# A change to a kernel

A Trainium2 kernel in raw Bass. Each change is traced through the code before it is run; then its result is given, and at the end why.

## The inputs

From the reference program:

~~~python
kernel_name = 'mk_flamingo_gated_d1_seqx_r8_34ac9a'
~~~

The reference program's inputs, by name, type and shape:

~~~text
x: float32 [16, 128, 256]
ctx_2048: float32 [16, 128, 256]
g_xattn: float32 [1]
g_ffn: float32 [1]
L0_xattn_ssm_kernel: float32 [16, 256]
L0_xattn_D: float32 [16]
L0_ffn_w_norm: float32 [256]
L0_ffn_w_router: float32 [256, 32]
L0_ffn_w_gate: float32 [32, 256, 176]
L0_ffn_w_up: float32 [32, 256, 176]
L0_ffn_w_down: float32 [32, 176, 256]
L0_ffn_sw_gate: float32 [256, 704]
L0_ffn_sw_up: float32 [256, 704]
L0_ffn_sw_down: float32 [704, 256]
L0_ffn_w_shared_gate: float32 [256, 1]
~~~

## The kernel

This version passes the check below. Parts that the changes do not touch are left out, as marked.

~~~python
from contextlib import ExitStack
import concourse.bass as bass
from concourse import mybir
F32 = mybir.dt.float32
F32R = mybir.dt.float32r
BF16 = mybir.dt.bfloat16
U32 = mybir.dt.uint32
ALU = mybir.AluOpType
ACT = mybir.ActivationFunctionType
AX = mybir.AxisListType
P = 128
B, S, L = 16, 128, 256
HD = 8
H = S // HD
G, GB = 4, 4
NP_ = H // 2
E, K, F = 32, 4, 176
FC = F // 2
CAP = 128
FS = 704
NF = FS // P
FR = FS - NF * P
NJ = NF + 1
ROW = L + E + 1
NR = E + 1
U = 8
ACCR = B * S + CAP
KPAD = 384
KVR = 8
HPARTS = 4
TILES_AT = [[4, 5], [6], [7, 8], [9], [10, 11], [12], [13, 14], [15]]
FAR = 1.0e6
LN_EPS, RMS_EPS = 1e-5, 1e-6
def flamingo_block(nc, x, ctx_in, g_xattn, g_ffn, ssm_kernel, ssm_D, w_norm, w_router, w_gate, w_up,
                   w_down, sw_gate, sw_up, sw_down, w_shared_gate, out):
    scratch_k = nc.dram_tensor("kernel_padded", [H, KPAD], F32).ap()
    buf = nc.dram_tensor("dispatched", [E * CAP, ROW], F32).ap()
    accs = [nc.dram_tensor(f"expert_sum{i}", [ACCR, L], F32).ap() for i in range(2)]
    with ExitStack() as stack:
        def sb(name, shape, dt=F32):
            return stack.enter_context(nc.sbuf_tensor(name, shape, dt))
        def ps(name, shape):
            return stack.enter_context(nc.psum_tensor(name, shape, F32))
        def sem(name):
            return stack.enter_context(nc.semaphore(name))
        x_sb = sb("x_sb", [P, B, L])
        KT, QT, TTN, KVN = 4096, 4096, H * L, KVR * 2 * GB * 2 * 48
        WGU, WD = 2 * 2 * F, 2 * L
        e_sizes = [U * WGU, U * WD, U * ROW, 2 * 2 * CAP, 2 * F, 2 * F, 2 * 2 * CAP, U * L]
        arena = sb("arena", [P, max(KT + QT + TTN + KVN, sum(e_sizes))])
        kT = arena[:, 0:KT].rearrange("m (g p e i) -> m g p e i", g=G, p=NP_, i=HD)
        qT = arena[:, KT:KT + QT].rearrange("l (g p e i) -> l g p e i", g=G, p=NP_, i=HD)
        TT = arena[:, KT + QT:KT + QT + TTN].rearrange("m (h l) -> m h l", h=H)
        o_kv = KT + QT + TTN
        kv = arena[:, o_kv:o_kv + KVN].rearrange("m (p e n) -> m p e n", p=KVR, n=48)
        e_parts, at = [], 0
        for n in e_sizes:
            e_parts.append(arena[:, at:at + n])
            at += n
        wgu = e_parts[0].rearrange("p (e c f) -> p e c f", e=U, c=2)
        wd = e_parts[1].rearrange("p (e c f) -> p e c f", e=U, c=2)
        xe = e_parts[2].rearrange("p (e r) -> p e r", e=U)
        xeT = e_parts[3].rearrange("p (e c n) -> p e c n", e=2, c=2)
        sge = e_parts[4].rearrange("p (e f) -> p e f", e=2)
        ae = e_parts[5].rearrange("p (e f) -> p e f", e=2)
        aeT = e_parts[6][0:FC].rearrange("p (e c n) -> p e c n", e=2, c=2)
        ye = e_parts[7].rearrange("p (e l) -> p e l", e=U)
        sum0 = arena[:, 0:B * L].rearrange("p (i b l) -> p i b l", i=2 * G, b=2)
        ctx_st = sb("ctx_st", [P, GB, L])
        q_st = sb("q_st", [P, GB, L])
        Z = sb("Z", [P, 2, 16, HD, HD])
        oT = sb("oT", [P, 2 * GB, S])
        LO, HI = 0, 1
        def split(name, shape, more=0):
            with nc.sbuf_tensor(name + "_raw", [P, shape[0] * shape[1] + more], F32) as raw:
                pass
            low = sb(name + "_low", [P] + shape, F32R)
            high = sb(name + "_high", [P] + shape, F32R)
            return raw, (low, high)
        xnT = [sb("xnT_" + n, [P, 2, GB * S], F32R) for n in ("low", "high")]
        raw, act = split("act", [NJ, GB * S], H * L - NJ * GB * S)
        act_raw = raw[:, 0:NJ * GB * S].rearrange("p (j n) -> p j n", j=NJ)
        hankel = raw[:, 0:H * L].rearrange("m (h l) -> m h l", l=L)
        sum1 = raw[:, 0:B * L].rearrange("p (i b l) -> p i b l", i=2 * G, b=2)
        rows = sb("rows", [P, GB, ROW])
        silu_s = ctx_st[:, 0:2].rearrange("p a l -> p (a l)")
        lgT = ctx_st[:, 2:4].rearrange("p a l -> p (a l)")
        raw, swgu = split("swgu", [2, 2 * FS])
        swgu_raw = raw[:].rearrange("p (c f) -> p c f", c=2)
        raw, swd = split("swd", [NJ, L])
        swd_raw = raw[:].rearrange("p (j l) -> p j l", j=NJ)
        raw, wr = split("wr", [2, P])
        wr_raw = raw[:].rearrange("p (c e) -> p c e", c=2)
        wsg = sb("wsg", [P, 2])
        wn = sb("wn", [P, 2])
        lg = sb("lg", [P, GB, NR])
        ident = sb("ident", [P, P])
# ... lines 98 to 107 left out
        neg_half = sb("neg_half", [P, B])
        zrow = sb("zrow", [P, ROW])
        st6 = sb("st6", [P, B, 6])
        mvq = sb("mvq", [P, B, 2])
# ... lines 112 to 127 left out
        M = sb("M", [P, GB, E], BF16)
# ... lines 129 to 135 left out
        def f32(ap):
            return ap.bitcast(F32)
        Y = ps("Y", [P, 4, 512])
        pg = ps("pg", [P, 512])
        pu = ps("pu", [P, 512])
        pd = ps("pd", [P, 2, L])
        pm = ps("pm", [P, 512])
        tbank = [pg[:], pu[:], pd[:].rearrange("p a l -> p (a l)"), pm[:]]
        Y0 = Y[:, 0:2, :].rearrange("p a (b l) -> p (a b) l", l=L)
        Y1 = Y[:, 2:4, :]
        names = """send_open wait_held ker_in gate_in wr_in wr_ready wn_in sw_in swd_in w_high w_low kpad_out buf_init acc_init
            out_done consts ident_ready kp_zero kp_ready z_ready tanh_done stats_ready rq_ready powed q_ready tr1_done
            k_evac q_evac flip_done tt_ready kv_ready conv_done y_used o_ready oT_done x1_ready base_coef
            base_ready xn_ready xn_tr xnT_high xnT_ready lgT_done lgT_ready lg_done topk_ready exp_done rows_ready m_ready
            rank_done dst_ready dispatched gate_done up_done silu_done act_ready act_high act_low down_done down_used dve_step pool_step
            e_tr e_xT e_gu e_silu e_act e_atr e_aT e_y e_yout fin_add sum1_added""".split()
        s = {n: sem(n) for n in names}
        x_sem = [sem(f"x_in{g}") for g in range(G)]
        ctx_sem = [sem(f"ctx_in{i}") for i in range(GB)]
        hankel_sem = [sem(f"hankel_in{i}") for i in range(HPARTS)]
        disp_sem = s["dispatched"]
        w_sem = [sem(f"w_in{i}") for i in range(U)]
        xe_sem = [sem(f"xe_in{i}") for i in range(U)]
        add_sem = [sem(f"added{i}") for i in range(2)]
        facc0 = [sem(f"sum0_in{i}") for i in range(2 * G)]
        facc1 = [sem(f"sum1_in{i}") for i in range(2 * G)]
        CREDIT = 2
        def done(e):
            return e + (CREDIT + 1)
        def free(e):
            return e + (CREDIT - 1)
        def s_done(n):
            return n + 2
        def s_free(n):
            return n + 1
        TAIL = 2
        def sum_of(u, last):
            return u % 2 if not last or u < U - TAIL else 0
        def added(k):
            return 16 * k + 16
# ... lines 176 to 178 left out
        def _(sp):
# ... lines 180 to 182 left out
            def load_x(g):
                sp.dma_start(x_sb[:, GB * g:GB * g + GB, :],
                             x[GB * g:GB * g + GB].rearrange("b s l -> s b l")).then_inc(x_sem[g], 16)
# ... lines 186 to 192 left out
            for i in range(HPARTS):
                h0, hn = i * H // HPARTS, H // HPARTS
                sp.dma_start(hankel[:, h0:h0 + hn, :],
                             bass.AP(scratch_k.tensor, scratch_k.offset + h0 * KPAD, [[1, P], [KPAD, hn], [1, L]])
                             ).then_inc(hankel_sem[i], 16)
            load_x(2)
# ... lines 199 to 202 left out
            sp.dma_start(wsg[:], w_shared_gate.rearrange("(p c) e -> p (c e)", c=2)).then_inc(s["wr_in"], 16)
            sp.dma_start(wn[:], w_norm.rearrange("(p c) -> p c", c=2)).then_inc(s["wn_in"], 16)
            for t in range(GB, B):
                sp.wait_ge(s["tr1_done"], t - GB + 1)
                sp.dma_start(ctx_st[:, t % GB, :], ctx_in[t]).then_inc(ctx_sem[t % GB], 16)
                if t == 2 * GB - 1:
                    for j, w in enumerate((sw_gate, sw_up)):
                        w = w.rearrange("(p c) f -> p c f", c=2)
                        rest = 2 * NF * P + j * FR
                        sp.dma_start(swgu_raw[:, :, j * NF * P:(j + 1) * NF * P], w[:, :, 0:NF * P]).then_inc(s["sw_in"], 16)
                        sp.dma_start(swgu_raw[:, :, rest:rest + FR], w[:, :, NF * P:]).then_inc(s["sw_in"], 16)
                    sp.dma_start(swd_raw[:, 0:NF, :], sw_down[0:NF * P, :].rearrange("(j p) l -> p j l", p=P)).then_inc(s["swd_in"], 16)
                    sp.dma_start(swd_raw[0:FR, NF, :], sw_down[NF * P:FS, :]).then_inc(s["swd_in"], 16)
            sp.wait_ge(s["z_ready"], 1)
            sp.dma_start(buf.rearrange("(e p) r -> p e r", p=P), zrow[:].rearrange("p (o r) -> p o r", o=1).broadcast_to([P, E, ROW])).then_inc(s["buf_init"], 16)
            for a in accs:
                sp.dma_start(a.rearrange("(n p) l -> p n l", p=P),
                             zrow[:, 0:L].rearrange("p (o r) -> p o r", o=1).broadcast_to([P, ACCR // P, L])).then_inc(s["acc_init"], 16)
            def weights(e, slot):
                sp.dma_start(wgu[:, slot, :, 0:F], w_gate[bass.ds(e, 1)].rearrange("o (p c) f -> p (o c) f", c=2)).then_inc(w_sem[slot], 16)
                sp.dma_start(wgu[:, slot, :, F:2 * F], w_up[bass.ds(e, 1)].rearrange("o (p c) f -> p (o c) f", c=2)).then_inc(w_sem[slot], 16)
                sp.dma_start(wd[0:FC, slot, :, :], w_down[bass.ds(e, 1)].rearrange("o (p c) f -> p (o c) f", c=2)).then_inc(w_sem[slot], 16)
            sp.wait_ge(s["conv_done"], NP_ * G)
            sp.wait_ge(s["o_ready"], NP_ * G)
            for e in range(U):
                weights(e, e)
            sp.wait_ge(disp_sem, 16 * GB * K * G)
            for e in range(U):
                sp.dma_start(xe[:, e, :], buf[e * CAP:(e + 1) * CAP, :]).then_inc(xe_sem[e], 16)
            with sp.Fori(1, E // U) as i:
                for u in range(U):
                    sp.wait_ge(s["e_y"], done(U * i + (u - U)))
                    weights(i * U + u, u)
                    sp.wait_ge(s["e_yout"], done(U * i + (u - U)))
                    sp.dma_start(xe[:, u, :], buf[bass.ds((i * U + u) * CAP, CAP), :]).then_inc(xe_sem[u], 16)
            sp.wait_ge(add_sem[1], added(ALL1))
            for i in range(2 * G):
# ... lines 240 to 243 left out
            for i in range(2 * G):
                sp.wait_ge(s["fin_add"], i + 1)
                sp.dma_start(out[2 * i:2 * i + 2].rearrange("b s l -> s b l"), x_sb[:, 2 * i:2 * i + 2, :]).then_inc(s["out_done"], 16)
            sp.wait_ge(s["out_done"], 16 * 2 * G)
        @block.gpsimd
        def _(pool):
            step = [0]
            def link(ins):
                step[0] += 1
                ins.then_inc(s["pool_step"], 1)
                pool.wait_ge(s["pool_step"], step[0])
            link(pool.memset(kp, 0.0))
            pool.sem_inc(s["kp_zero"], 1)
            link(pool.memset(ident[:], 0.0))
            link(pool.affine_select(out=ident[:], in_=ident[:], compare_op=ALU.not_equal, fill=1.0, base=0,
                                    pattern=[[-1, P]], channel_multiplier=1))
            pool.sem_inc(s["ident_ready"], 1)
            link(pool.memset(neg_half[:], -0.5))
            link(pool.memset(wr_raw[:, :, NR:], 0.0))
            last_slot = pool.to_reg(E * CAP - 1)
            last_row = pool.to_reg(ACCR - 1)
            def rsqrt(dst_, src_, sem_, n):
                pool.tensor_tensor(dst_, src_, neg_half[:, 0:n], ALU.pow).then_inc(sem_, 1)
# ... lines 267 to 271 left out
            def query_scales(g):
                pool.wait_ge(s["stats_ready"], g + 1)
                rsqrt(rq[:, GB * g:GB * g + GB], vq[:, GB * g:GB * g + GB], s["rq_ready"], GB)
# ... lines 275 to 287 left out
            def products(g, p):
                k = kT[:, bass.ds(g, 1), p].rearrange("m o e i -> m (o e) i")
                o = kv[:, p % KVR].rearrange("m e (a r t) -> m e a r t", a=3, r=4)
                for blk, (lo, hi) in enumerate(((0, 0), (0, 4), (4, 4))):
                    i0 = k[:, :, lo:lo + 4].rearrange("m e (r t) -> m e r t", t=1).broadcast_to([P, 16, 4, 4])
                    i1 = k[:, :, hi:hi + 4].rearrange("m e (t r) -> m e t r", t=1).broadcast_to([P, 16, 4, 4])
                    ins = pool.tensor_tensor(o[:, :, blk], i0, i1, ALU.mult)
                ins.then_inc(s["kv_ready"], 1)
# ... lines 296 to 301 left out
            def send(g):
                pool.wait_ge(s["dst_ready"], g + 1)
                pool.wait_ge(s["rows_ready"], g + 1)
                pool.sem_inc(s["send_open"], 1)
                for b in range(GB):
                    for k in range(K):
                        pool.indirect_dma_start(buf, bass.IndirectOffsetOnAxis(ap=dsu[:, b * K + k:b * K + k + 1], axis=0),
                                                rows[:, b, :], None, bounds_check=last_slot, oob_is_err=False
                                                ).then_inc(disp_sem, 16)
            def scales(g):
                pool.wait_ge(s["x1_ready"], g + 1)
                rsqrt(rs[:], vs[:], s["powed"], 2 * GB)
            def act_low(gs, js):
                for j in js:
                    w = min(P, FS - j * P)
                    pool.wait_ge(s["act_high"], NJ * gs + j + 1)
                    pool.tensor_tensor(act[LO][0:w, j, :], act_raw[0:w, j, :], f32(act[HI][0:w, j, :]), ALU.subtract
                                       ).then_inc(s["act_low"], 1)
            def next_products(g, first, end):
                for p in range(first, end):
                    pool.wait_ge(s["conv_done"], NP_ * g + p + 1)
                    products(g + 1, p)
            pool.wait_ge(s["k_evac"], 2 * GB)
            next_products(0, 0, NP_ // 2)
            def low(ready, low_, raw, high):
                pool.wait_ge(s["w_high"], ready)
                pool.tensor_tensor(low_, raw, f32(high), ALU.subtract).then_inc(s["w_low"], 1)
            low(1, wr[LO][:], wr_raw, wr[HI][:])
            scales(0)
            for c in range(2):
                low(c + 2, swgu[LO][:, c], swgu_raw[:, c], swgu[HI][:, c])
            low(4, swd[LO][:, 0:NF], swd_raw[:, 0:NF], swd[HI][:, 0:NF])
            low(5, swd[LO][0:FR, NF], swd_raw[0:FR, NF], swd[HI][0:FR, NF])
            pool.wait_ge(s["k_evac"], B)
            pool.wait_ge(s["buf_init"], 16)
            next_products(0, NP_ // 2, NP_)
            with pool.Fori(1, G - 1) as g:
                send(g - 1)
                next_products(g, 0, NP_ // 2)
                act_low(g - 1, range(2))
                scales(g)
                act_low(g - 1, range(2, NJ))
                next_products(g, NP_ // 2, NP_)
            send(G - 2)
            act_low(G - 2, range(2))
            scales(G - 1)
            act_low(G - 2, range(2, NJ))
            send(G - 1)
            pool.wait_ge(s["acc_init"], 32)
            def add(i, u, first=False, last=False):
                a = sum_of(u, last)
                k = U // 2 * i + u // 2
                if last and u >= U - TAIL:
                    k = U // 2 * i + u - (U - TAIL) // 2
                pool.wait_ge(s["e_yout"], done(U * i + u))
                if not first:
                    pool.wait_ge(add_sem[a], added(k - 1))
                pool.sem_inc(s["send_open"], 1)
                pool.indirect_dma_start(accs[a], bass.IndirectOffsetOnAxis(ap=ide[:, u:u + 1], axis=0),
                                        ye[:, u, :], None, compute_op=ALU.add, bounds_check=last_row
                                        ).then_inc(add_sem[a], 16)
            for u in range(U):
                add(0, u, first=u < 2)
            with pool.Fori(1, E // U - 1) as i:
                for u in range(U):
                    add(i, u)
            for u in range(U):
                add(E // U - 1, u, last=True)
        @block.scalar
        def _(act_e):
            def evac_inputs(t):
                g, b = t // GB, t % GB
                act_e.wait_ge(s["tr1_done"], t + 1)
                act_e.activation(kT[:, g].rearrange("m p (c b h) i -> m c p b (h i)", c=2, b=GB)[:, :, :, b],
                                 tbank[b][:, 0:2 * P].rearrange("m (c p r) -> m c p r", c=2, p=NP_), ACT.Copy
                                 ).then_inc(s["k_evac"], 1)
                act_e.activation(qT[:, g].rearrange("m p (h c b) i -> m c (p h) b i", c=2, b=GB)[:, :, :, b],
                                 tbank[b][:, 2 * P:4 * P].rearrange("m (c h i) -> m c h i", c=2, i=HD), ACT.Copy
                                 ).then_inc(s["q_evac"], 1)
            for t in range(GB):
                evac_inputs(t)
            for n in range(8):
                act_e.wait_ge(s["flip_done"], n + 1)
                act_e.activation(TT[:, 2 * n:2 * n + 2, :], Y[:, n % 4, :].rearrange("m (h l) -> m h l", h=2), ACT.Copy
                                 ).then_inc(s["tt_ready"], 1)
            act_e.wait_ge(s["wr_in"], 32)
            act_e.activation(wr_raw[:, :, E], wsg[:], ACT.Copy).then_inc(s["wr_ready"], 1)
            def silu_chunk(gs, j):
                act_e.wait_ge(s["gate_done"], NJ * gs + j + 1)
                act_e.wait_ge(s["act_ready"], s_free(NJ * gs + j))
                if j < NF:
                    ins = act_e.activation(silu_s[:], pg[:], ACT.Silu)
                else:
                    ins = act_e.activation(silu_s[P - FR:P, :], pg[0:FR, :], ACT.Silu)
                ins.then_inc(s["silu_done"], 1)
            def act_high(gs, j):
                w = min(P, FS - j * P)
                act_e.wait_ge(s["act_ready"], s_done(NJ * gs + j))
                act_e.activation(act[HI][0:w, j, :], act_raw[0:w, j, :], ACT.Copy).then_inc(s["act_high"], 1)
            def shared_parts(gs):
                for j in range(NJ):
                    silu_chunk(gs, j)
                    act_high(gs, j)
            def xn_parts(g):
                for c in range(2):
                    act_e.wait_ge(s["xn_tr"], 2 * g + c + 1)
                    act_e.activation(xnT[HI][:, c], Y1[:, c, :], ACT.Copy,
                                     scale=wn[:, c:c + 1]).then_inc(s["xnT_high"], 1)
                act_e.wait_ge(s["lgT_done"], g + 1)
                act_e.activation(lgT[:], pm[:], ACT.Copy).then_inc(s["lgT_ready"], 1)
            def base_rows(g):
                act_e.wait_ge(s["base_coef"], g + 1)
                for b in range(GB):
                    xb = x_sb[:, bass.ds(g * GB + b, 1), :].rearrange("p o l -> p (o l)")
                    ins = act_e.activation(xb, xb, ACT.Identity, bias=bb[:, b:b + 1], scale=ba[:, b:b + 1])
                ins.then_inc(s["base_ready"], 1)
            def exps(g):
                act_e.wait_ge(s["topk_ready"], g + 1)
                for b in range(GB):
                    act_e.activation(ex[:, b, :], lg[:, b, 0:E], ACT.Exp, bias=nmx[:, b:b + 1],
                                     accum_out=esum[:, b:b + 1])
                act_e.activation(ez[:], lg[:, :, E], ACT.Exp, scale=-1.0).then_inc(s["exp_done"], 1)
            act_e.wait_ge(s["wr_ready"], 1)
            act_e.activation(wr[HI][:], wr_raw, ACT.Copy).then_inc(s["w_high"], 1)
            for t in range(GB, B):
                evac_inputs(t)
            act_e.wait_ge(s["sw_in"], 64)
            for c in range(2):
                act_e.activation(swgu[HI][:, c], swgu_raw[:, c], ACT.Copy).then_inc(s["w_high"], 1)
            act_e.wait_ge(s["swd_in"], 32)
            act_e.activation(swd[HI][:, 0:NF], swd_raw[:, 0:NF], ACT.Copy).then_inc(s["w_high"], 1)
            act_e.activation(swd[HI][0:FR, NF], swd_raw[0:FR, NF], ACT.Copy).then_inc(s["w_high"], 1)
            act_e.sem_inc(s["silu_done"], 1)
            act_e.wait_ge(s["gate_in"], 32)
            act_e.activation(tg[:], gates[:], ACT.Tanh).then_inc(s["tanh_done"], 1)
            act_e.wait_ge(s["wn_in"], 16)
            xn_parts(0)
            base_rows(0)
            exps(0)
            with act_e.Fori(1, G) as g:
                shared_parts(g - 1)
                xn_parts(g)
                base_rows(g)
                exps(g)
            shared_parts(G - 1)
            def e_xT(e, u):
                act_e.wait_ge(s["e_tr"], e + 1)
                act_e.wait_ge(s["e_gu"], free(e))
                for c in range(2):
                    ins = act_e.activation(xeT[:, u % 2, c, :], Y[:, 2 + u % 2, c * P:(c + 1) * P], ACT.Copy,
                                           scale=wn[:, c:c + 1])
                ins.then_inc(s["e_xT"], 1)
            def e_step(i, u, last=False):
                if not last:
                    e_xT(U * i + (u + 1), u + 1)
                act_e.wait_ge(s["e_gu"], done(U * i + u))
                act_e.wait_ge(s["e_act"], free(U * i + u))
                act_e.activation(sge[:, u % 2, :], Y[:, u % 2, 0:F], ACT.Silu).then_inc(s["e_silu"], 1)
            act_e.sem_inc(s["e_xT"], CREDIT)
            e_xT(0, 0)
            with act_e.Fori(0, E // U - 1) as i:
                for u in range(U):
                    e_step(i, u)
            for u in range(U):
                e_step(E // U - 1, u, u == U - 1)
        @block.vector
        def _(dve):
            def chain(base):
                n = [0]
                def link(ins):
                    n[0] += 1
                    ins.then_inc(s["dve_step"], 1)
                    dve.wait_ge(s["dve_step"], base + n[0])
                link.n = n
                return link
            def x_tile(g, b):
                return x_sb[:, bass.ds(g * GB + b, 1), :].rearrange("p o l -> p (o l)")
            for n in ("act_ready", "down_used"):
                dve.sem_inc(s[n], 1)
            link0 = chain(0)
            dve.wait_ge(s["ker_in"], 32)
            dve.tensor_tensor(kp[:, P - 1:P], kp[:, P - 1:P], d_sb[:], ALU.add).then_inc(s["kp_ready"], 1)
            def q_stats(g):
                dve.wait_ge(x_sem[g], 16)
                for b in range(GB * g, GB * g + GB):
                    ins = dve.bn_stats(st6[:, b, :], x_sb[:, b, :])
                link0(ins)
                for b in range(GB * g, GB * g + GB):
                    ins = dve.bn_aggr(mvq[:, b, :], st6[:, b, :])
                link0(ins)
                dve.tensor_scalar(vq[:, GB * g:GB * g + GB], mvq[:, GB * g:GB * g + GB, 1], LN_EPS, None, ALU.add
                                  ).then_inc(s["stats_ready"], 1)
            def query(t):
                dve.wait_ge(s["rq_ready"], t // GB + 1)
                if t >= GB:
                    dve.wait_ge(s["tr1_done"], t - GB + 1)
                dve.tensor_scalar(q_st[:, t % GB, :], x_sb[:, t, :], mvq[:, t, 0:1], rq[:, t:t + 1],
                                  ALU.subtract, ALU.mult).then_inc(s["q_ready"], 1)
            q_stats(0)
            for t in range(GB):
# ... lines 502 to 507 left out
            n0 = link0.n[0]
            def mult(g, p):
                if p >= 2 or not (isinstance(g, int) and g == 0):
                    dve.wait_ge(s["o_ready"], NP_ * g + (p - 1))
# ... lines 512 to 524 left out
            def reduce(g, p):
                dve.wait_ge(s["y_used"], NP_ * g + p + 1)
                dve.tensor_reduce(oT[:, :, 2 * HD * p:2 * HD * (p + 1)].rearrange("l e (a j) -> l a e j", a=2),
                                  Z[:, p % 2].rearrange("l (a e) j t -> l a e j t", a=2), AX.X, ALU.add).then_inc(s["o_ready"], 1)
            def act_chunk(gs, j):
                dve.wait_ge(s["silu_done"], s_done(NJ * gs + j))
                if j < NF:
                    dve.wait_ge(s["up_done"], NF * gs + j + 1)
                    ins = dve.tensor_tensor(act_raw[:, j, :], silu_s[:], pu[:], ALU.mult)
                else:
                    ins = dve.tensor_tensor(act_raw[0:FR, j, :], silu_s[P - FR:P, :], pg[P - FR:P, :], ALU.mult)
                ins.then_inc(s["act_ready"], 1)
            def act_low(gs, j):
                w = min(P, FS - j * P)
                dve.wait_ge(s["act_high"], NJ * gs + j + 1)
                dve.tensor_tensor(act[LO][0:w, j, :], act_raw[0:w, j, :], f32(act[HI][0:w, j, :]), ALU.subtract
                                  ).then_inc(s["act_low"], 1)
            def down_evac(gs, half):
                dve.wait_ge(s["down_done"], 2 * gs + half + 1)
                dve.wait_ge(s["base_ready"], gs + 1)
                for b in range(2 * half, 2 * half + 2):
                    ins = dve.scalar_tensor_tensor(out=x_tile(gs, b), in0=pd[:, b % 2, :], scalar=sgf[:, b:b + 1],
                                                   in1=x_tile(gs, b), op0=ALU.mult, op1=ALU.add)
                ins.then_inc(s["down_used"], 1)
            NL = 23
            def tokens(g, shared, last=False):
                link = chain(n0 + NL * g)
                dve.wait_ge(s["oT_done"], g + 1)
# ... lines 553 to 555 left out
                link(ins)
                dve.sem_inc(s["wait_held"], 1)
                for b in range(GB):
                    ins = dve.bn_stats(st6[:, b, :], x_tile(g, b))
                link(ins)
                dve.sem_inc(s["wait_held"], 1)
                for b in range(GB):
                    ins = dve.bn_aggr(mv[:, b, :], st6[:, b, :])
# ... lines 564 to 583 left out
                for c in range(2):
                    dve.wait_ge(s["xnT_high"], 2 * g + c + 1)
                    dve.scalar_tensor_tensor(out=xnT[LO][:, c], in0=Y1[:, c, :],
                                             scalar=wn[:, c:c + 1], in1=f32(xnT[HI][:, c]),
                                             op0=ALU.mult, op1=ALU.subtract).then_inc(s["xnT_ready"], 1)
                if not last:
                    mult(g + 1, 0)
                dve.wait_ge(s["lg_done"], g + 1)
                link(dve.tensor_copy(lg[:], pm[:].rearrange("p (b n) -> p b n", b=GB)[:, :, 0:NR]))
                dve.sem_inc(s["wait_held"], 1)
                for b in range(GB):
                    ins = dve.max(mx[:, b, :], lg[:, b, 0:E])
                link(ins)
                dve.tensor_scalar(nmx[:], mx[:, :, 0], -1.0, None, ALU.mult).then_inc(s["topk_ready"], 1)
                for b in range(GB):
                    ins = dve.max_index(ix[:, b, :], mx[:, b, :], lg[:, b, 0:E])
# ... lines 600 to 613 left out
                for b in range(GB):
                    dve.tensor_scalar(rows[:, b, L:L + E], ex[:, b, :], esum[:, b:b + 1], None, ALU.mult)
                    ins = dve.tensor_copy(rows[:, b, L + E:ROW], tok[:, bass.ds(g * GB + b, 1)])
                ins.then_inc(s["rows_ready"], 1)
                dve.wait_ge(s["rank_done"], g + 1)
                link(dve.tensor_tensor(rk[:], pm[:, 0:GB * E].rearrange("p (b e) -> p b e", b=GB),
                                       carry[:].rearrange("p (b e) -> p b e", b=1).broadcast_to([P, GB, E]), ALU.add))
                dve.tensor_tensor(carry[:], carry[:], pm[:, GB * E:(GB + 1) * E], ALU.add)
                link(dve.tensor_scalar(ge[:], rk[:], float(CAP), FAR, ALU.is_ge, ALU.mult))
                link(dve.tensor_tensor(rk[:], rk[:], slot0[:].rearrange("p (b e) -> p b e", b=1).broadcast_to([P, GB, E]), ALU.add))
                link(dve.tensor_tensor(rk[:], rk[:], ge[:], ALU.add))
                link(dve.tensor_tensor(pk[:], oh[:], rk[:].rearrange("p b (k e) -> p b k e", k=1).broadcast_to([P, GB, K, E]), ALU.mult))
                link(dve.tensor_reduce(dst[:], pk[:], AX.X, ALU.add))
                dve.tensor_copy(dsu[:], dst[:].rearrange("p b k -> p (b k)")).then_inc(s["dst_ready"], 1)
# ... lines 628 to 630 left out
                link(dve.reciprocal(ez[:], ez[:]))
                link(dve.tensor_scalar(sgf[:], ez[:], tg[:, 1:2], None, ALU.mult))
                assert link.n[0] == NL, link.n[0]
            dve.wait_ge(s["consts"], 1)
            dve.wait_ge(s["q_evac"], GB)
            for p in range(NP_):
                mult(0, p)
                if p:
                    reduce(0, p - 1)
# ... lines 640 to 643 left out
            dve.wait_ge(s["q_evac"], B)
            dve.wait_ge(s["tanh_done"], 1)
            tokens(0, False)
            def group(g, last):
                reduce(g, 0)
                for p in range(2, NP_):
                    mult(g, p)
                    reduce(g, p - 1)
                    if p % 2 == 0:
                        act_chunk(g - 1, p // 2 - 1)
                reduce(g, NP_ - 1)
                tokens(g, True, last)
            with dve.Fori(1, G - 1) as g:
                group(g, False)
            group(G - 1, True)
            for j in range(NJ):
                act_chunk(G - 1, j)
                act_low(G - 1, j)
            for n in ("e_act", "e_aT", "e_yout"):
                dve.sem_inc(s[n], CREDIT)
            down_evac(G - 1, 0)
            down_evac(G - 1, 1)
            def e_act(e, u):
                dve.wait_ge(s["e_silu"], e + 1)
                dve.wait_ge(s["e_atr"], free(e))
                dve.tensor_tensor(ae[:, u % 2, :], sge[:, u % 2, :], Y[:, u % 2, F:2 * F], ALU.mult).then_inc(s["e_act"], 1)
            def e_aT(e, u):
                dve.wait_ge(s["e_atr"], done(e))
                dve.wait_ge(s["e_y"], free(e))
                dve.tensor_copy(aeT[:, u % 2], (pg, pu)[u % 2][0:FC, 0:2 * CAP].rearrange("f (c n) -> f c n", c=2)
                                ).then_inc(s["e_aT"], 1)
            def e_yout(i, u, first):
                e = U * i + u
                if not first:
                    dve.wait_ge(add_sem[u % 2], added(U // 2 * i + (u // 2 - U // 2)))
                dve.wait_ge(s["e_y"], done(e))
                dve.tensor_copy(ide[:, u:u + 1], xe[:, u, ROW - 1:ROW])
                dve.tensor_scalar(ye[:, u, :], (pd[:, 0, :], pm[:, 0:L])[u % 2], xe[:, u, bass.ds(e + L, 1)], None,
                                  ALU.mult).then_inc(s["e_yout"], 1)
            def e_step(i, u, first=False, last=False):
                e = U * i + u
                if not last or u + 2 < U:
                    e_act(e + 2, u + 2)
                if not last or u + 1 < U:
                    e_aT(e + 1, u + 1)
                e_yout(i, u, first)
            e_act(0, 0)
            e_act(1, 1)
            e_aT(0, 0)
            for u in range(U):
                e_step(0, u, first=True)
            with dve.Fori(1, E // U - 1) as i:
                for u in range(U):
                    e_step(i, u)
            for u in range(U):
                e_step(E // U - 1, u, last=True)
            def add_sum(i, part, sem_):
                dve.wait_ge(sem_, 16)
                xs = x_sb[:, 2 * i:2 * i + 2, :]
                return dve.tensor_tensor(xs, xs, part[:, i], ALU.add)
            for i in range(2 * G):
                ins = add_sum(i, sum1, facc1[i])
            ins.then_inc(s["sum1_added"], 1)
            dve.wait_ge(s["sum1_added"], 1)
            for i in range(2 * G):
                add_sum(i, sum0, facc0[i]).then_inc(s["fin_add"], 1)
        @block.tensor
        def _(pe):
            pe.wait_ge(s["ident_ready"], 1)
            def input_transposes(t):
                b = t % GB
                pe.wait_ge(ctx_sem[b], 16 * (t // GB + 1))
                pe.wait_ge(s["q_ready"], t + 1)
                if t >= GB:
                    pe.wait_ge(s["q_evac"], t - GB + 1)
                for c in range(2):
                    pe.transpose(tbank[b][:, c * P:(c + 1) * P], ctx_st[:, b, c * P:(c + 1) * P], ident[:])
                for c in range(2):
                    ins = pe.transpose(tbank[b][:, (2 + c) * P:(3 + c) * P], q_st[:, b, c * P:(c + 1) * P], ident[:])
                ins.then_inc(s["tr1_done"], 1)
            for t in range(GB):
                input_transposes(t)
            for n in range(8):
# ... lines 727 to 730 left out
                pe.matmul(Y[:, n % 4, :], flip[:], hankel[:, 2 * n:2 * n + 2, :].rearrange("m h l -> m (h l)"),
                          start=True, stop=True).then_inc(s["flip_done"], 1)
            def conv(g, p, first=False):
                pe.wait_ge(s["kv_ready"], NP_ * g + p + 1)
# ... lines 735 to 746 left out
            PARTS = ((HI, HI), (HI, LO), (LO, HI))
            def split_product(out_, operands):
                n = len(PARTS) * len(operands)
                for k in range(n):
                    if k % len(PARTS) == 0:
                        lhsT, rhs = operands[k // len(PARTS)]()
                    a, b = PARTS[k % len(PARTS)]
                    ins = pe.matmul(out_, lhsT(a), rhs(b), start=(k == 0), stop=(k == n - 1))
                return ins
            def columns(w, c, o):
                return lambda: ((lambda part: w[part][:, c, o:o + P]), (lambda part: xnT[part][:, c, :]))
            def gate_up(gs, j):
                pe.wait_ge(s["silu_done"], s_free(NJ * gs + j))
                pe.wait_ge(s["xnT_ready"], 2 * gs + 2)
                if j == 0:
                    pe.wait_ge(s["act_ready"], s_free(NJ * gs))
                first = j * P if j < NF else 2 * NF * P
                split_product(pg[:], [columns(swgu, c, first) for c in range(2)]).then_inc(s["gate_done"], 1)
                if j < NF:
                    pe.wait_ge(s["act_ready"], s_free(NJ * gs + j))
                    split_product(pu[:], [columns(swgu, c, (NF + j) * P) for c in range(2)]).then_inc(s["up_done"], 1)
            def down(gs, half):
                pe.wait_ge(s["act_low"], NJ * gs + NJ - 1)
                pe.wait_ge(s["down_used"], s_free(2 * gs + half))
                for b in range(2 * half, 2 * half + 2):
                    def chunk(j):
                        if b == 2 * half and j == NJ - 1:
                            pe.wait_ge(s["act_low"], NJ * gs + NJ)
                        w = min(P, FS - j * P)
                        return (lambda part: act[part][0:w, j, b * S:(b + 1) * S]), (lambda part: swd[part][0:w, j, :])
                    ins = split_product(pd[:, b % 2, :], [lambda j=j: chunk(j) for j in range(NJ)])
                ins.then_inc(s["down_done"], 1)
            def out_tr(g):
                pe.wait_ge(s["o_ready"], NP_ * g + NP_)
                for b in range(GB):
                    for c in range(2):
                        ins = pe.transpose(Y0[:, b, c * P:(c + 1) * P], oT[:, c * GB + b, :], ident[:])
                ins.then_inc(s["oT_done"], 1)
            def xn_transposes(g):
                pe.wait_ge(s["xn_ready"], g + 1)
                for c in range(2):
                    for b in range(GB):
                        ins = pe.transpose(Y1[:, c, b * S:(b + 1) * S], rows[:, b, c:L:2], ident[:])
                    ins.then_inc(s["xn_tr"], 1)
            def logits(g):
                pe.wait_ge(s["xnT_ready"], 2 * g + 2)
                ins = split_product(pm[:], [columns(wr, c, 0) for c in range(2)])
                ins.then_inc(s["lgT_done"], 1)
            def logit_transposes(g):
                pe.wait_ge(s["lgT_ready"], g + 1)
                for b in range(GB):
                    ins = pe.transpose(pm[:, b * P:(b + 1) * P], lgT[:, b * S:(b + 1) * S], ident[:])
                ins.then_inc(s["lg_done"], 1)
            def rank(g):
                pe.wait_ge(s["m_ready"], g + 1)
                for b in range(GB):
                    o = pm[:, b * E:(b + 1) * E]
                    pe.matmul(o, tri[:], M[:, b, :], start=True, stop=(b == 0))
                    for a in range(b):
                        pe.matmul(o, ones[:], M[:, a, :], start=False, stop=(a == b - 1))
                for a in range(GB):
                    ins = pe.matmul(pm[:, GB * E:(GB + 1) * E], ones[:], M[:, a, :], start=(a == 0), stop=(a == GB - 1))
                ins.then_inc(s["rank_done"], 1)
# ... lines 810 to 823 left out
            pe.wait_ge(s["w_low"], 5)
            def group(g, last):
                for p in range(2, NP_):
                    conv(g, p)
                    if p % 2 == 0:
                        gate_up(g - 1, p // 2 - 1)
                out_tr(g)
                for j in range(3, NJ):
                    gate_up(g - 1, j)
                xn_transposes(g)
                if not last:
                    conv(g + 1, 0)
                logits(g)
                if not last:
                    conv(g + 1, 1)
                logit_transposes(g)
                down(g - 1, 0)
                rank(g)
                down(g - 1, 1)
            with pe.Fori(1, G - 1) as g:
                group(g, False)
            group(G - 1, True)
            for j in range(NJ):
                gate_up(G - 1, j)
            down(G - 1, 0)
            for n in ("e_gu", "e_atr", "e_y"):
                pe.sem_inc(s[n], CREDIT)
            def x_tr(e, i, u):
                pe.wait_ge(xe_sem[u], 16 * i + 16)
                pe.wait_ge(s["e_xT"], free(e))
                for c in range(2):
                    ins = pe.transpose(Y[:, 2 + u % 2, c * P:(c + 1) * P], xe[:, u, c:L:2], ident[:])
                ins.then_inc(s["e_tr"], 1)
            def gate_up_e(e, i, u):
                pe.wait_ge(w_sem[u], 48 * i + 48)
                pe.wait_ge(s["e_xT"], done(e))
                pe.wait_ge(s["e_act"], free(e))
                for c in range(2):
                    ins = pe.matmul(Y[:, u % 2, 0:2 * F], xeT[:, u % 2, c, :], wgu[:, u, c, :], start=(c == 0), stop=(c == 1))
                ins.then_inc(s["e_gu"], 1)
            def a_tr(e, u):
                pe.wait_ge(s["e_act"], done(e))
                pe.wait_ge(s["e_aT"], free(e))
                for c in range(2):
                    ins = pe.transpose((pg, pu)[u % 2][0:FC, c * CAP:(c + 1) * CAP], ae[:, u % 2, c:F:2], ident[:])
                ins.then_inc(s["e_atr"], 1)
            def down_e(e, u):
                pe.wait_ge(s["e_aT"], done(e))
                pe.wait_ge(s["e_yout"], free(e))
                for c in range(2):
                    ins = pe.matmul((pd[:, 0, :], pm[:, 0:L])[u % 2], aeT[:, u % 2, c, :], wd[0:FC, u, c, :],
                                    start=(c == 0), stop=(c == 1))
                ins.then_inc(s["e_y"], 1)
            def at(i, u):
                return U * i + u, i + u // U, u % U
            def e_step(i, u, last):
                for ahead, part in ((3, x_tr), (2, gate_up_e)):
                    if not last or u + ahead < U:
                        part(*at(i, u + ahead))
                if not last or u + 1 < U:
                    a_tr(at(i, u + 1)[0], (u + 1) % U)
                down_e(at(i, u)[0], u)
            x_tr(*at(0, 0))
            x_tr(*at(0, 1))
            gate_up_e(*at(0, 0))
            down(G - 1, 1)
            x_tr(*at(0, 2))
            gate_up_e(*at(0, 1))
            pe.wait_ge(s["down_used"], s_done(2 * G - 1))
            a_tr(0, 0)
            with pe.Fori(0, E // U - 1) as i:
                for u in range(U):
                    e_step(i, u, False)
            for u in range(U):
                e_step(E // U - 1, u, True)
_INS = ['x', 'ctx_2048', 'g_xattn', 'g_ffn', 'L0_xattn_ssm_kernel', 'L0_xattn_D', 'L0_ffn_w_norm', 'L0_ffn_w_router',
        'L0_ffn_w_gate', 'L0_ffn_w_up', 'L0_ffn_w_down', 'L0_ffn_sw_gate', 'L0_ffn_sw_up', 'L0_ffn_sw_down',
        'L0_ffn_w_shared_gate']
def kernel(**inputs):
    import numpy as _np
    import concourse.bacc as _bacc
    from concourse import mybir as _mybir
    from concourse.bass_utils import run_bass_kernel_spmd as _run
    nc = _bacc.Bacc("TRN2", target_bir_lowering=False, num_devices=1)
    arrays, args = {}, []
    for name in _INS:
        a = _np.ascontiguousarray(inputs[name])
        arrays[f"in_{name}_dram"] = a
        args.append(nc.dram_tensor(f"in_{name}_dram", a.shape, _mybir.dt.from_np(a.dtype), kind="ExternalInput").ap())
    args.append(nc.dram_tensor("out_0_dram", (B, S, L), F32, kind="ExternalOutput").ap())
# ... lines 914 to 917 left out
~~~

## The check

Each version is built for the chip and then run in the instruction-level simulator with its race detector on. The run must end, and the outputs must be finite and agree with the reference within bounds. A version can fail by a data race, a semaphore race, a deadlock, NaN or inf, wrong values, a read of memory that it has not written, or a refusal by the build. The simulator fills memory that was never written with NaN and refuses most reads of bytes that still belong to an earlier tile.

## Change 1, to the kernel above

~~~diff
--- before.py
+++ after.py
@@ -46,25 +46,32 @@
         x_sb = sb("x_sb", [P, B, L])
         KT, QT, TTN, KVN = 4096, 4096, H * L, KVR * 2 * GB * 2 * 48
         WGU, WD = 2 * 2 * F, 2 * L
-        e_sizes = [U * WGU, U * WD, U * ROW, 2 * 2 * CAP, 2 * F, 2 * F, 2 * 2 * CAP, U * L]
-        arena = sb("arena", [P, max(KT + QT + TTN + KVN, sum(e_sizes))])
+        WR = 4
+        e_split = [U * WGU, WR * WGU, 2 * 2 * CAP, 2 * 2 * CAP]
+        e_rest = [U * WD, U * ROW, 2 * F, 2 * F, 2 * 2 * CAP, U * L]
+        ARENA = max(KT + QT + TTN + KVN, sum(e_split) + sum(e_rest))
+        with nc.sbuf_tensor("arena", [P, ARENA], F32) as arena:
+            pass
+        wgu_low = sb("wgu_low", [P, U, 2, 2 * F], F32R)
+        wgu_high = sb("wgu_high", [P, WR, 2, 2 * F], F32R)
+        xeT = [sb("xeT_" + n, [P, 2, 2, CAP], F32R) for n in ("low", "high")]
+        rest = sb("expert_rest", [P, ARENA - sum(e_split)])
         kT = arena[:, 0:KT].rearrange("m (g p e i) -> m g p e i", g=G, p=NP_, i=HD)
         qT = arena[:, KT:KT + QT].rearrange("l (g p e i) -> l g p e i", g=G, p=NP_, i=HD)
         TT = arena[:, KT + QT:KT + QT + TTN].rearrange("m (h l) -> m h l", h=H)
         o_kv = KT + QT + TTN
         kv = arena[:, o_kv:o_kv + KVN].rearrange("m (p e n) -> m p e n", p=KVR, n=48)
         e_parts, at = [], 0
-        for n in e_sizes:
-            e_parts.append(arena[:, at:at + n])
+        for n in e_rest:
+            e_parts.append(rest[:, at:at + n])
             at += n
-        wgu = e_parts[0].rearrange("p (e c f) -> p e c f", e=U, c=2)
-        wd = e_parts[1].rearrange("p (e c f) -> p e c f", e=U, c=2)
-        xe = e_parts[2].rearrange("p (e r) -> p e r", e=U)
-        xeT = e_parts[3].rearrange("p (e c n) -> p e c n", e=2, c=2)
-        sge = e_parts[4].rearrange("p (e f) -> p e f", e=2)
-        ae = e_parts[5].rearrange("p (e f) -> p e f", e=2)
-        aeT = e_parts[6][0:FC].rearrange("p (e c n) -> p e c n", e=2, c=2)
-        ye = e_parts[7].rearrange("p (e l) -> p e l", e=U)
+        wgu_raw = arena[:, 0:U * WGU].rearrange("p (e c f) -> p e c f", e=U, c=2)
+        wd = e_parts[0].rearrange("p (e c f) -> p e c f", e=U, c=2)
+        xe = e_parts[1].rearrange("p (e r) -> p e r", e=U)
+        sge = e_parts[2].rearrange("p (e f) -> p e f", e=2)
+        ae = e_parts[3].rearrange("p (e f) -> p e f", e=2)
+        aeT = e_parts[4][0:FC].rearrange("p (e c n) -> p e c n", e=2, c=2)
+        ye = e_parts[5].rearrange("p (e l) -> p e l", e=U)
         sum0 = arena[:, 0:B * L].rearrange("p (i b l) -> p i b l", i=2 * G, b=2)
         ctx_st = sb("ctx_st", [P, GB, L])
         q_st = sb("q_st", [P, GB, L])
@@ -148,7 +155,7 @@
             k_evac q_evac flip_done tt_ready kv_ready conv_done y_used o_ready oT_done x1_ready base_coef
             base_ready xn_ready xn_tr xnT_high xnT_ready lgT_done lgT_ready lg_done topk_ready exp_done rows_ready m_ready
             rank_done dst_ready dispatched gate_done up_done silu_done act_ready act_high act_low down_done down_used dve_step pool_step
-            e_tr e_xT e_gu e_silu e_act e_atr e_aT e_y e_yout fin_add sum1_added""".split()
+            e_tr e_xT_high e_xT e_high e_low0 e_low1 e_gu e_silu e_act e_atr e_aT e_y e_yout fin_add sum1_added""".split()
         s = {n: sem(n) for n in names}
         x_sem = [sem(f"x_in{g}") for g in range(G)]
         ctx_sem = [sem(f"ctx_in{i}") for i in range(GB)]
@@ -160,6 +167,7 @@
         facc0 = [sem(f"sum0_in{i}") for i in range(2 * G)]
         facc1 = [sem(f"sum1_in{i}") for i in range(2 * G)]
         CREDIT = 2
+        AHEAD = 4
         def done(e):
             return e + (CREDIT + 1)
         def free(e):
@@ -219,8 +227,8 @@
                 sp.dma_start(a.rearrange("(n p) l -> p n l", p=P),
                              zrow[:, 0:L].rearrange("p (o r) -> p o r", o=1).broadcast_to([P, ACCR // P, L])).then_inc(s["acc_init"], 16)
             def weights(e, slot):
-                sp.dma_start(wgu[:, slot, :, 0:F], w_gate[bass.ds(e, 1)].rearrange("o (p c) f -> p (o c) f", c=2)).then_inc(w_sem[slot], 16)
-                sp.dma_start(wgu[:, slot, :, F:2 * F], w_up[bass.ds(e, 1)].rearrange("o (p c) f -> p (o c) f", c=2)).then_inc(w_sem[slot], 16)
+                sp.dma_start(wgu_raw[:, slot, :, 0:F], w_gate[bass.ds(e, 1)].rearrange("o (p c) f -> p (o c) f", c=2)).then_inc(w_sem[slot], 16)
+                sp.dma_start(wgu_raw[:, slot, :, F:2 * F], w_up[bass.ds(e, 1)].rearrange("o (p c) f -> p (o c) f", c=2)).then_inc(w_sem[slot], 16)
                 sp.dma_start(wd[0:FC, slot, :, :], w_down[bass.ds(e, 1)].rearrange("o (p c) f -> p (o c) f", c=2)).then_inc(w_sem[slot], 16)
             sp.wait_ge(s["conv_done"], NP_ * G)
             sp.wait_ge(s["o_ready"], NP_ * G)
@@ -348,6 +356,12 @@
             act_low(G - 2, range(2, NJ))
             send(G - 1)
             pool.wait_ge(s["acc_init"], 32)
+            def low(i, u):
+                pool.wait_ge(s["e_high"], U * i + u + 1)
+                pool.tensor_tensor(wgu_low[:, u, 1, :], wgu_raw[:, u, 1, :], f32(wgu_high[:, u % WR, 1, :]), ALU.subtract
+                                   ).then_inc(s["e_low1"], 1)
+            for u in range(AHEAD):
+                low(0, u)
             def add(i, u, first=False, last=False):
                 a = sum_of(u, last)
                 k = U // 2 * i + u // 2
@@ -360,6 +374,8 @@
                 pool.indirect_dma_start(accs[a], bass.IndirectOffsetOnAxis(ap=ide[:, u:u + 1], axis=0),
                                         ye[:, u, :], None, compute_op=ALU.add, bounds_check=last_row
                                         ).then_inc(add_sem[a], 16)
+                if not last or u + AHEAD < U:
+                    low(i + (u + AHEAD) // U, (u + AHEAD) % U)
             for u in range(U):
                 add(0, u, first=u < 2)
             with pool.Fori(1, E // U - 1) as i:
@@ -443,27 +459,34 @@
                 xn_parts(g)
                 base_rows(g)
                 exps(g)
+            def high(i, u):
+                act_e.wait_ge(w_sem[u], 48 * i + 48)
+                act_e.activation(wgu_high[:, u % WR], wgu_raw[:, u], ACT.Copy).then_inc(s["e_high"], 1)
+            for u in range(WR - 1):
+                high(0, u)
             shared_parts(G - 1)
             def e_xT(e, u):
                 act_e.wait_ge(s["e_tr"], e + 1)
                 act_e.wait_ge(s["e_gu"], free(e))
                 for c in range(2):
-                    ins = act_e.activation(xeT[:, u % 2, c, :], Y[:, 2 + u % 2, c * P:(c + 1) * P], ACT.Copy,
+                    ins = act_e.activation(xeT[HI][:, u % 2, c, :], Y[:, 2 + u % 2, c * P:(c + 1) * P], ACT.Copy,
                                            scale=wn[:, c:c + 1])
-                ins.then_inc(s["e_xT"], 1)
+                ins.then_inc(s["e_xT_high"], 1)
             def e_step(i, u, last=False):
-                if not last:
-                    e_xT(U * i + (u + 1), u + 1)
-                act_e.wait_ge(s["e_gu"], done(U * i + u))
-                act_e.wait_ge(s["e_act"], free(U * i + u))
+                e = U * i + u
+                if not last or u + 1 < U:
+                    e_xT(e + 1, (u + 1) % U)
+                act_e.wait_ge(s["e_gu"], done(e))
+                act_e.wait_ge(s["e_act"], free(e))
                 act_e.activation(sge[:, u % 2, :], Y[:, u % 2, 0:F], ACT.Silu).then_inc(s["e_silu"], 1)
-            act_e.sem_inc(s["e_xT"], CREDIT)
+                if not last or u + WR - 1 < U:
+                    high(i + (u + WR - 1) // U, (u + WR - 1) % U)
             e_xT(0, 0)
             with act_e.Fori(0, E // U - 1) as i:
                 for u in range(U):
                     e_step(i, u)
             for u in range(U):
-                e_step(E // U - 1, u, u == U - 1)
+                e_step(E // U - 1, u, True)
         @block.vector
         def _(dve):
             def chain(base):
@@ -653,6 +676,10 @@
                         act_chunk(g - 1, p // 2 - 1)
                 reduce(g, NP_ - 1)
                 tokens(g, True, last)
+            def low(i, u):
+                dve.wait_ge(s["e_high"], U * i + u + 1)
+                dve.tensor_tensor(wgu_low[:, u, 0, :], wgu_raw[:, u, 0, :], f32(wgu_high[:, u % WR, 0, :]), ALU.subtract
+                                  ).then_inc(s["e_low0"], 1)
             with dve.Fori(1, G - 1) as g:
                 group(g, False)
             group(G - 1, True)
@@ -661,8 +688,18 @@
                 act_low(G - 1, j)
             for n in ("e_act", "e_aT", "e_yout"):
                 dve.sem_inc(s[n], CREDIT)
+            for u in range(AHEAD - 1):
+                low(0, u)
+            dve.sem_inc(s["e_xT"], CREDIT)
             down_evac(G - 1, 0)
             down_evac(G - 1, 1)
+            def xT_low(e, u):
+                dve.wait_ge(s["e_xT_high"], e + 1)
+                for c in range(2):
+                    ins = dve.scalar_tensor_tensor(out=xeT[LO][:, u % 2, c, :], in0=Y[:, 2 + u % 2, c * P:(c + 1) * P],
+                                                   scalar=wn[:, c:c + 1], in1=f32(xeT[HI][:, u % 2, c, :]),
+                                                   op0=ALU.mult, op1=ALU.subtract)
+                ins.then_inc(s["e_xT"], 1)
             def e_act(e, u):
                 dve.wait_ge(s["e_silu"], e + 1)
                 dve.wait_ge(s["e_atr"], free(e))
@@ -682,12 +719,20 @@
                                   ALU.mult).then_inc(s["e_yout"], 1)
             def e_step(i, u, first=False, last=False):
                 e = U * i + u
+                if not last or u + 3 < U:
+                    xT_low(e + 3, u + 3)
                 if not last or u + 2 < U:
                     e_act(e + 2, u + 2)
                 if not last or u + 1 < U:
                     e_aT(e + 1, u + 1)
                 e_yout(i, u, first)
+                if not last or u + AHEAD < U:
+                    low(i + (u + AHEAD) // U, (u + AHEAD) % U)
+            xT_low(0, 0)
+            xT_low(1, 1)
             e_act(0, 0)
+            low(0, AHEAD - 1)
+            xT_low(2, 2)
             e_act(1, 1)
             e_aT(0, 0)
             for u in range(U):
@@ -855,19 +900,22 @@
                     ins = pe.transpose(Y[:, 2 + u % 2, c * P:(c + 1) * P], xe[:, u, c:L:2], ident[:])
                 ins.then_inc(s["e_tr"], 1)
             def gate_up_e(e, i, u):
-                pe.wait_ge(w_sem[u], 48 * i + 48)
+                pe.wait_ge(s["e_low0"], e + 1)
+                pe.wait_ge(s["e_low1"], e + 1)
                 pe.wait_ge(s["e_xT"], done(e))
                 pe.wait_ge(s["e_act"], free(e))
-                for c in range(2):
-                    ins = pe.matmul(Y[:, u % 2, 0:2 * F], xeT[:, u % 2, c, :], wgu[:, u, c, :], start=(c == 0), stop=(c == 1))
-                ins.then_inc(s["e_gu"], 1)
+                w = (wgu_low[:, u], wgu_high[:, u % WR])
+                split_product(Y[:, u % 2, 0:2 * F],
+                              [lambda c=c: ((lambda part: xeT[part][:, u % 2, c, :]), (lambda part: w[part][:, c, :]))
+                               for c in range(2)]).then_inc(s["e_gu"], 1)
             def a_tr(e, u):
                 pe.wait_ge(s["e_act"], done(e))
                 pe.wait_ge(s["e_aT"], free(e))
                 for c in range(2):
                     ins = pe.transpose((pg, pu)[u % 2][0:FC, c * CAP:(c + 1) * CAP], ae[:, u % 2, c:F:2], ident[:])
                 ins.then_inc(s["e_atr"], 1)
-            def down_e(e, u):
+            def down_e(e, i, u):
+                pe.wait_ge(w_sem[u], 48 * (i + 1))
                 pe.wait_ge(s["e_aT"], done(e))
                 pe.wait_ge(s["e_yout"], free(e))
                 for c in range(2):
@@ -882,7 +930,7 @@
                         part(*at(i, u + ahead))
                 if not last or u + 1 < U:
                     a_tr(at(i, u + 1)[0], (u + 1) % U)
-                down_e(at(i, u)[0], u)
+                down_e(*at(i, u))
             x_tr(*at(0, 0))
             x_tr(*at(0, 1))
             gate_up_e(*at(0, 0))
~~~

### Trace

1. The hunks in order.
 - Layout: the arena becomes a freed overlay. `wgu_low`, `wgu_high` (4 slots), `xeT` low/high and `expert_rest` are allocated over it; `wgu_raw` is arena[:, 0:U*WGU].
 - Semaphores: adds `e_xT_high`, `e_high`, `e_low0`, `e_low1`; adds AHEAD = 4.
 - SP: gate and up weights load into `wgu_raw`.
 - Pool: `low(i, u)` for c = 1, four before the adds and one after each add.
 - Scalar: `high` casts weights, three ahead of `shared_parts(G - 1)`. `e_xT` writes xeT[HI] and increments `e_xT_high`. The `e_xT` credit is removed.
 - Vector: `low` for c = 0, the `e_xT` credit, `xT_low`, new order in the prologue and in e_step.
 - PE: `gate_up_e` waits on `e_low0`/`e_low1` and uses split_product; `down_e` waits on `w_sem`.

2. Sizes. WGU = 704, WD = 512, ROW = 289. e_split = 5632 + 2816 + 512 + 512 = 9472. e_rest = 4096 + 2312 + 352 + 352 + 512 + 2048 = 9672. The total is 19144, against 4096 + 4096 + 4096 + 6144 = 18432 for the attention parts. ARENA is 19144 and `rest` holds exactly 9672. Growth is 712 words, 2848 bytes. The printed tensors add to about 190 KB of roughly 208 KiB usable, and some declarations are left out, so the exact total cannot be formed. The growth is small.

3. Do the new tensors overwrite live attention data? `wgu_high` covers words 5632 to 8447 (qT and the start of TT), and xeT covers 8448 to 9471 (TT). The first writer is `high(0, 0)`, behind `act_e.wait_ge(w_sem[u], 48 * i + 48)`. SP issues those loads only after `conv_done` 32 and `o_ready` 32. The last convolution has then read TT and kv, and the last reduce, with the multiplies before it, has finished. That pair of waits closes the overlay.

4. In-place low. `wgu_low` sits at the address of `wgu_raw`. Each subtract reads raw element k and writes low element k, the same shape as the `swgu` split. Vector takes c = 0 and Pool c = 1, so they are disjoint. Both wait `e_high` >= e + 1, after Scalar has read the whole slot. Slot u is reloaded only after `e_y` of expert e - 8, and PE waited on both lows before that expert's gate product. The loop closes.

5. `wgu_high` ring, WR = 4. In `e_step` for e, Scalar writes high(e + 3), which reuses the slot of e - 1. Readers of that slot are Vector low, Pool low and PE for e - 1. The same Scalar step waited `e_gu` >= done(e) = e + 3, two of them credit, so gate products 0..e are complete and their lows before them. For e = 0 the target is slot 3, unused so far. For e = 5 it is expert 8, slot 0, last used by expert 4, which has finished. The ring holds.

6. xeT and Y banks in steady state. xT_low(e) waits `e_xT_high` >= e + 1, and Scalar had waited `e_gu` >= free(e) = e + 1, meaning experts up to e - 2 are finished, so xeT[LO][u % 2] is free. x_tr(e) waits `e_xT` >= e + 1, two credits included, so xT_low(e - 2) has read its bank. Scalar's read of that bank precedes Vector's by `e_xT_high`. No two engines meet in one bank.

7. Operand legality. The `xT_low` instruction has one PSUM tensor input (Y) and one SBUF input (xeT[HI]); the Trainium skill's PSUM page allows VectorE at most one tensor input from PSUM. Pool's `low` touches only SBUF. The gate product writes 352 fp32 columns, inside one bank. Both operands are F32R on each split part.

8. The prologue, where the producer of `e_xT` moved from Scalar to Vector. Does Vector reach `xT_low(0, 0)` in time? Vector's order after the last group is: act_chunk/act_low(3, j); credits for `e_act`, `e_aT`, `e_yout`; low(0, 0..2); `dve.sem_inc(s["e_xT"], CREDIT)`; down_evac(3, 0); down_evac(3, 1); then xT_low(0, 0).
 - low(0, 0..2) needs `e_high` 1..3, which Scalar posts before `shared_parts(3)` on SP's loads alone. That part progresses.
 - After the credit `e_xT` = 2.

9. PE's order at the same place: gate_up(3, j), down(3, 0), the credits, `x_tr(*at(0, 0))`, `x_tr(*at(0, 1))`, `gate_up_e(*at(0, 0))`, then `down(G - 1, 1)`.
 - x_tr(0) needs `e_xT` >= 1 and x_tr(1) needs >= 2. Both pass on the credit.
 - gate_up_e(0) needs `e_low0` >= 1 and `e_low1` >= 1, which arrive, and then `pe.wait_ge(s["e_xT"], done(e))`, that is >= 3.

10. Who supplies the third `e_xT`? In the new code only `ins.then_inc(s["e_xT"], 1)` inside xT_low increments it beyond the credit; Scalar's e_xT now increments `e_xT_high`. The third count is xT_low(0, 0), which Vector's queue holds behind down_evac(3, 1).

11. What does down_evac(3, 1) wait for? `dve.wait_ge(s["down_done"], 2 * gs + half + 1)` gives 8. `down` increments by one per half: groups 0 to 2 give 6 and down(3, 0) gives 7. The eighth is down(3, 1), which PE issues only after gate_up_e(0). down_evac(3, 0) at 7 passes.
 - PE therefore waits for Vector's xT_low(0, 0), and Vector waits for PE's down(3, 1). Neither queue can pass its own wait.
 - In the old code Scalar supplied e_xT(0) without depending on down_evac, so that cycle did not exist.

12. Could unprinted code break it? The gaps before PE's main loop precede group 1 or lie in `conv`, and cannot supply down(3, 1) without the last gate/up products. The vector prologue after `group(G - 1, True)` is printed whole, as is PE's. The gap in tokens could only evacuate earlier groups' halves. The cycle rests on printed lines.

13. Remaining places. Pool passes low(0, 0..2); its low(0, 3) needs the fourth `e_high`, from Scalar's e_step(0, 0), which waits for `e_gu` >= 3, so Pool and Scalar stall behind the same cycle. `down_e` waits `w_sem` 48 * (i + 1), already met by the high path. SP's reload waits on `e_y` and also stalls.

14. Weighing. Steps 2 to 7 show no race, illegal operand or unwritten read before this point. Steps 9 to 11 give a two-engine cycle that holds on every schedule: PE at `e_xT` >= 3 with value 2, Vector at `down_done` >= 8 with value 7. The forecast is a deadlock at the entry to the expert phase.

Verdict before the run: it deadlocks (chance of passing: 3 in 100).

### Result

The version deadlocked.

~~~text
DeadlockException: Deadlock detected!
simulate(): machine quiescent with 6 timeline(s) still parked — deadlock:
  Core 0: PE waits for DVE, DVE waits for PE.
  The program has branches, so an instruction said to be still to come may never run.
  Core 0: PE is stuck at I-3772 (EventSemaphore, just before kernel.py:799): e_xT (Sem164) is 2 and must be >= 3. DVE I-2302 (TensorScalarPtr, kernel.py:699) would add 1, but comes 4 instructions after I-2297, where DVE is stuck; 23 more instructions would add to it.
  Core 0: DVE is stuck at I-2297 (EventSemaphore, just before kernel.py:569): down_done (Sem158) is 7 and must be >= 8. PE I-3817 (Matmult, kernel.py:799) would add 1, but comes 43 instructions after I-3772, where PE is stuck.
  Core 0: PL is stuck at I-730 (TensorTensor, kernel.py:361): e_high (Sem165) is 3 and must be >= 4. ACT I-1200 (Activation, kernel.py:464) would add 1, but comes 3 instructions after I-1192, where ACT is stuck; 12 more instructions would add to it.
  Core 0: ACT is stuck at I-1192 (RegisterAlu, just before kernel.py:481): e_gu (Sem168) is 2 and must be >= 3. PE I-3778 (Matmult, kernel.py:799) would add 1, but comes 6 instructions after I-3772, where PE is stuck; 15 more instructions would add to it.
  Core 0: SP is stuck at I-4231 (FusedRegOps, just before kernel.py:230): e_y (Sem173) is 2 and must be >= 3. PE I-3884 (Matmult, kernel.py:922) would add 1, but comes 81 instructions after I-3772, where PE is stuck; 15 more instructions would add to it.
~~~

## Trying a fix

Steps 9 to 11 found this cycle. PE waits for `e_xT` 3 at value 2, Vector for `down_done` 8 at value 7. ACT, PL and SP wait behind it. The repair must place `xT_low(0, 0)` ahead of `down_evac(G - 1, 1)`, which leaves PE's chosen overlap unchanged.

~~~diff
--- before.py
+++ after.py
@@ -693,5 +693,4 @@
             dve.sem_inc(s["e_xT"], CREDIT)
             down_evac(G - 1, 0)
-            down_evac(G - 1, 1)
             def xT_low(e, u):
                 dve.wait_ge(s["e_xT_high"], e + 1)
@@ -730,4 +729,5 @@
                     low(i + (u + AHEAD) // U, (u + AHEAD) % U)
             xT_low(0, 0)
+            down_evac(G - 1, 1)
             xT_low(1, 1)
             e_act(0, 0)
~~~

`xT_low(0, 0)` now needs only `x_tr` of expert 0 and Scalar's `e_xT(0, 0)`, both reachable before `down(G - 1, 1)`. PE then gets its third `e_xT`, issues the eighth `down_done`, and Vector continues. The moved instruction touches neither `pd` nor `x_sb`. Counts through the expert steps close as well. The remaining risk is a race or a value error in the split weights that the deadlock hid; the recounted slot and bank waits make it small. Chance of passing: 86 in 100.

The patched version passed the check.

The run confirms that the cycle is gone and that the expert phase ends with values in bounds; it was not run on a chip. Both hunks make one move. It cures the fault and keeps the change and PE's order; `down_evac(G - 1, 1)` now follows `xT_low(0, 0)`. "The moved instruction touches neither `pd` nor `x_sb`" fits `xT_low`; the line moved, `down_evac`, touches both. PE's `down(G - 1, 1)` before `gate_up_e(*at(0, 0))` is another place, untried, so "must" in the try is too strong.

## Why change 1 failed

The deciding rule comes from the code: each engine executes its own stream in order, so two engines hang when each waits for an increment that stands behind the other's wait. Before the change, Scalar posted `e_xT` itself, and nothing ahead of that post in its queue depended on `down_evac(G - 1, 1)`. A chip would hang too, since these are real semaphore waits; no chip run is shown.

The trace in hindsight. Steps 9 to 11 decided it and hold. The stalls of Pool, Scalar and SP that step 13 foresaw are confirmed as well.

Step 1 is false in "one after each add": under `if not last or u + AHEAD < U`, the last four adds have none. The verdict does not depend on it.

Step 12 spoke of the left-out lines of `tokens`. The message bears it out: the vector engine stood at the wait for 8, which belongs to `down_evac(G - 1, 1)`. The doubts closed in steps 2 to 7 (space, ring reuse, operand rules) agree with the patched version's pass, in the simulator only.

To carry over. When an increment moves to another engine's queue, list every wait ahead of it there, and check that none needs work which the waiting engine issues only after its own wait, above all in the hand-ordered prologue between two phases.
